# A change to a kernel

A Trainium2 kernel in raw Bass. Each change is traced through the code before it is run; then its result is given, and at the end why.

## The inputs

The reference program's inputs, by name, type and shape:

~~~text
x: float32 [6250, 64]
src: int32 [200000]
dst: int32 [200000]
edge_attr_32: float32 [200000, 32]
edge_type_4: int32 [200000]
L0_gnn_W: float32 [4, 64, 64]
L0_gnn_b: float32 [4, 64]
L0_gnn_w_ih: float32 [192, 64]
L0_gnn_w_hh: float32 [192, 64]
L0_gnn_b_ih: float32 [192]
L0_gnn_b_hh: float32 [192]
L1_gnn_W: float32 [64, 64]
L1_gnn_a: float32 [1, 128]
L3_gnn_u: float32 [16, 1]
L3_gnn_W1: float32 [97, 128]
L3_gnn_b1: float32 [128]
L3_gnn_W2: float32 [128, 64]
L3_gnn_b2: float32 [64]
~~~

## The kernel

This version passes the check below. Parts that the changes do not touch are left out, as marked.

~~~python
import concourse.bass as bass
from concourse import mybir
from contextlib import ExitStack
from itertools import count
F32 = mybir.dt.float32
BF16 = mybir.dt.bfloat16
F16 = mybir.dt.float16
F32R = mybir.dt.float32r
I32 = mybir.dt.int32
U16 = mybir.dt.uint16
U8 = mybir.dt.uint8
ALU = mybir.AluOpType
ACT = mybir.ActivationFunctionType
AX = mybir.AxisListType
P = 128
N = 6250
NB = 49
NP = NB * P
D = 64
FA = 32
KT = 4
STEPS = 4
E = 200000
EC = 1568
ET = P * EC
HID = 128
BIG = 3.4028234663852886e38
PAD = 1e38
LP, LC = 125, 1600
SW = 2048
NCOL = (E + P - 1) // P
GC = 16
NGC = (NCOL + GC - 1) // GC
COLS = KT * NP
CB = COLS // 512
SIZE_BITS = 18
TRASH = -(-NP * COLS >> SIZE_BITS) << SIZE_BITS
MARK = 1 << 29
ALL = TRASH + P * SW
LEVELS = 18
ROUNDS = 2 * (LEVELS - 11)
OFF = 1024
HQ = NP // 2
GW = 448
NG = HQ // GW
SEG = 256
NSG = SW // SEG
LIVE = -(-E // SW)
NX = -(-LIVE * NSG // P)
XR = NX * P
APART = 64
XALL = XR * NP + P * NSG * APART
UNIT = 2.0 ** 24
BPS = NB + 2
PPS = KT * NB + NX
SLAB = 49
NS = EC // SLAB
PACE = 429
LATE = 45
EXTRA_GROUP = 42
EXTRA_BLOCK = 42
LOT = 7
NL = NB // LOT
HALF = 25 * P
SPEC = 24
QW = 1568
NQ = NP // QW
assert LP * LC == E and LC <= SW and COLS % 512 == 0 and NP * COLS <= TRASH and ALL < MARK
assert NS * SLAB == EC and HQ == NG * GW and NQ * QW == NP and SPEC * P + D == HQ and KT < NX <= 2 * KT
def pieces(c):
    return KT if c <= NB else NX - KT
def walk(st):
    return list(range(BPS)) if st else [*range(NB - 4), NB, NB + 1, *range(NB - 4, NB)]
def first_pieces():
    found = []
    for st in range(STEPS):
        n = PPS * st
        for c in walk(st):
            found.append(((st, c), n))
            n += pieces(c)
    return dict(found)
FIRST_OF = first_pieces()
def piece_no(st, c, k):
    return FIRST_OF[st, c] + k
def widened_by():
    found, done = [], {"act": 0, "dve": 0}
    for n in range(STEPS * PPS):
        both = n >= FIRST_OF[0, NB - 1] or FIRST_OF[0, NB] <= n < FIRST_OF[0, NB] + NX
        who = "dve" if both and n % 2 == 0 else "act"
        done[who] += 1
        found.append((who, done[who]))
    return found
WIDENED = widened_by()
def slab_turns():
    usable = [BPS * i + c for i, first in enumerate((4, 1, 1)) for c in range(first, NB - 2)]
    scans, stores = {}, {}
    for n in range(NS):
        at = PACE * n // 100
        for q in range(2):
            scans[usable[at + q]] = (n, q)
        stores[usable[at + 1] + 1] = n
    return scans, stores
SCANS, STORES = slab_turns()
STORED_AT = {n: at for at, n in STORES.items()}
assert len(SCANS) == 2 * NS and len(STORES) == NS
GATHERED = {(11, 0): 1, (21, 42): 2}
assert all(STORED_AT[n] >= BPS * st and STORED_AT[n - 2] < BPS * (st - 1) + NB - 2 for (n, c), st in GATHERED.items())
def node_rows(tile, rows):
    even, odd = (rows.rearrange("(n t) f -> t n f", t=2)[k] for k in range(2))
    m = N // 2
    a, b = SPEC * P, D + 23 * P
    return ((tile[:, 0:SPEC, :], even[0:a, :].rearrange("(b p) f -> p b f", p=P)), (tile[0:m - a, SPEC, :], even[a:m, :]),
            (tile[D:P, SPEC, :], odd[0:D, :]), (tile[:, SPEC + 1:NB - 1, :], odd[D:b, :].rearrange("(b p) f -> p b f", p=P)),
            (tile[0:m - b, NB - 1, :], odd[b:m, :]))
class Chain:
    def __init__(self, eng, sem):
        self.eng, self.sem, self.n = eng, sem, 0
    def __call__(self, ins):
        self.n += 1
        ins.then_inc(self.sem, 1)
        self.eng.wait_ge(self.sem, self.n)
def in_turn(js):
    body, tail = js[:-2], js[-2:]
    return [(h, j) for j in body for h in range(2)] + [(h, j) for h in range(2) for j in tail]
def handed_over():
    n, at, cur, found = 0, [0, 0], [0, 0], []
    def run(order):
        nonlocal n
        for h, _ in order:
            n += 1
            at[h], cur[h] = n, 1 - cur[h]
    def both():
        nonlocal n
        n += 1
        for h in range(2):
            at[h], cur[h] = n, 1 - cur[h]
# ... lines 137 to 150 left out
TURNS, COMPARED, LAST = handed_over()
def build(nc, x, src, dst, attr, etype, W0, b0, wih, whh, bih, bhh, W1g, a1, u3, W13, b13, W23, b23, out):
    top = ExitStack()
    class Phase(ExitStack):
        def __init__(self):
            super().__init__()
            self.held = []
            self.callback(self.tidy)
        def tidy(self):
            for s in self.held:
                nc.gpsimd.sem_clear(s)
            nc.all_engine_barrier()
            for s in self.held:
                nc.release_semaphore(s)
    def sems(st, *names):
        made_here = [nc.alloc_semaphore(n) for n in names]
        st.held += made_here
        return made_here
    def dma_sems(*names):
        return [nc.alloc_semaphore(n) for n in names]
    made = count()
    def sb(st, name, shape, dt=F32):
        return st.enter_context(nc.sbuf_tensor(f"{name}_{next(made)}", shape, dt))
    ps_all = top.enter_context(nc.psum_tensor("ps_all", [P, 8 * 512], F32))
    def bank(b, n=1):
        return ps_all[:, b * 512:(b + n) * 512]
    def along(ap, n):
        p, k = ap.shape
        return ap.rearrange("p (k a) -> p k a", a=1).broadcast_to((p, k, n))
    def across(ap, k):
        p, n = ap.shape
        return ap.rearrange("p (a n) -> p a n", a=1).broadcast_to((p, k, n))
    def norm_dve(dve, link, X, feat, tiles, s_var, s_dev):
        t3, m1, v1, sd = tiles
        link(dve.tensor_reduce(m1[:, :], X, AX.X, ALU.add))
        link(dve.tensor_scalar(m1[:, :], m1[:, :], 1.0 / D, None, ALU.mult))
        link(dve.tensor_tensor(feat, X, along(m1[:, :], D), ALU.subtract))
        link(dve.tensor_tensor(t3, feat, feat, ALU.mult))
        link(dve.tensor_reduce(v1[:, :], t3, AX.X, ALU.add))
        dve.tensor_scalar(v1[:, :], v1[:, :], 1.0 / D, 1e-5, ALU.mult, ALU.add).then_inc(s_var, 1)
        dve.wait_ge(s_dev, 1)
        link(dve.reciprocal(sd[:, :], sd[:, :]))
        link(dve.tensor_scalar(feat, feat, 0.0, None, ALU.max))
        link(dve.tensor_tensor(feat, feat, along(sd[:, :], D), ALU.mult))
    def norm_act(act, tiles, s_var, s_dev):
        act.wait_ge(s_var, 1)
        act.activation(tiles[3][:, :], tiles[2][:, :], ACT.Sqrt).then_inc(s_dev, 1)
    def norm_tiles(st, tag):
        t3 = sb(st, tag + "t3", [P, NB, D])
        return [t3[:, :, :]] + [sb(st, tag + n, [P, NB]) for n in ("m1", "v1", "sd")]
    with top:
        mat_d = nc.dram_tensor("mat_d", (ALL, 1), U8).ap()
        mat = mat_d[0:NP * COLS, :].rearrange("(r c) a -> r (c a)", c=COLS)
        ext_d = nc.dram_tensor("ext_d", (XALL, 1), U8).ap()
        ext = ext_d[0:XR * NP, :].rearrange("(r c) a -> r (c a)", c=NP)
        msg_d = nc.dram_tensor("msg_d", (NP * KT, D), F32).ap()
        csum_d = nc.dram_tensor("csum_d", (NP * NP + P, 1), F32).ap()
        csum = csum_d[0:NP * NP, :].rearrange("(r c) a -> r (c a)", c=NP)
        edge_d = nc.dram_tensor("edge_d", (NP * NP + P, 1), U8).ap()
        edges = edge_d[0:NP * NP, :].rearrange("(r c) a -> r (c a)", c=NP)
        base_d = nc.dram_tensor("base_d", (NP, NP), F16).ap()
        F_d = nc.dram_tensor("F_d", (NP, D), F32).ap()
        key2_d = nc.dram_tensor("key2_d", (P * SW,), I32).ap()
        exF_d = nc.dram_tensor("exF_d", (3, NSG, P), F32).ap()
        exT_d = nc.dram_tensor("exT_d", (XR,), I32).ap()
        exC_d = nc.dram_tensor("exC_d", (XR,), F32).ap()
        seg_d = nc.dram_tensor("seg_d", (ET, 2 * FA), F32).ap()
        car_d = nc.dram_tensor("car_d", (P, 2 * FA), F32).ap()
        dot_d = nc.dram_tensor("dot_d", (NP,), F32).ap()
        dot3_d = nc.dram_tensor("dot3_d", (3, NP), BF16).ap()
# ... lines 221 to 231 left out
        X = sb(top, "X", [P, NB, D])
        core = ExitStack()
        G = sb(core, "G", [P, NP])
        with Phase() as ph:
# ... lines 236 to 272 left out
            RZ = [flat[:, k * 2 * GW:(k + 1) * 2 * GW].rearrange("p (k n) -> p k n", k=2) for k in range(2)]
# ... lines 274 to 277 left out
            MK = [flat[:, 512 + k * (QW // 4):512 + (k + 1) * (QW // 4)].bitcast(U8) for k in range(2)]
# ... lines 279 to 303 left out
            def slot(k, n, dt=F32):
                return ring[:, k, :].bitcast(dt)[:, 0:n]
# ... lines 306 to 310 left out
            S = ring[:, 5:7, :].rearrange("p k n -> p (k n)").bitcast(F32).rearrange("p (b f) -> p b f", f=2 * D)
# ... lines 312 to 315 left out
            CS = [R1[:, k * QW:(k + 1) * QW] for k in range(2)]
# ... lines 317 to 324 left out
            SUMMED = {piece_no(0, c, KT - 1): c for c in range(NB)}
            block = ph.enter_context(nc.Block())
            def turned(b, h):
                return bank(4 * b + 2 * h, 2)
            def widened(eng, n):
                who, nth = WIDENED[n]
                eng.wait_ge(s_cva if who == "act" else s_cvd, nth)
            def widen_ready(eng, n):
                eng.wait_ge(s_ld[n % 4], 16 * (n // 4 + 1))
                if n >= 6:
                    eng.wait_ge(s_us, n - 5)
            def rz_of(st, j):
                if j % 3 < 2:
                    return RZ[j % 3]
                free = ring[:, (PPS * (st + 1) - 2) % 6, :].bitcast(F32)
                return free[:, 0:2 * GW].rearrange("p (k n) -> p k n", k=2)
            def contracted(st, eng):
                eng.wait_ge(s_us, PPS * (st + 1))
            def block_of(st, c):
                return BPS * (st - 1) + c
# ... lines 345 to 362 left out
                def extra_placed():
                    pool.wait_ge(s_exo, 1)
                    pool.wait_ge(s_zx, 16 * 4)
                    for j in range(NSG):
                        pool.indirect_dma_start(ext_d, bass.IndirectOffsetOnAxis(i8["place"][:, j:j + 1], 0),
                                                one8[:, :], None).then_inc(s_xs, 16)
                def gathered(st):
                    if st == 0:
                        pool.wait_ge(s_ext, 32)
                    n = NB * (st + 1)
                    for k in range(3):
                        pool.wait_ge(s_td[k], 16 * ((n + 2 - k) // 3))
                    for g in range(NX):
                        pool.indirect_dma_start(te[:, g, :], None, msg_d,
                                                bass.IndirectOffsetOnAxis(exT[:, g:g + 1], 0)).then_inc(s_te, 16)
# ... lines 378 to 479 left out
                def sorting(n):
                    for t in range(ROUNDS):
                        for h in range(2):
                            at, cur = TURNS[t][h]
                            pe.wait_ge(s_cx[n], at)
                            to = turned(t % 2, h)
                            for a in range(8):
                                col = (8 * h + a) * P
                                mm = pe.transpose(to[:, a * P:(a + 1) * P], Xb[cur][:, col:col + P], ident[:, :])
                            mm.then_inc(s_pt[n], 1)
# ... lines 490 to 521 left out
                def product(c, to):
                    at = slice(c * P, (c + 1) * P)
                    if c == SPEC:
                        pe.matmul(to[0:D, :], G[:, c * P:c * P + D], Wt[0][:, :], start=True, stop=True)
                        pe.matmul(to[D:P, :], G[:, c * P + D:(c + 1) * P], Wt[1][:, :], start=True, stop=True).then_inc(s_tm, 1)
                    else:
                        pe.matmul(to, G[:, at], Wt[c > SPEC][:, :], start=True, stop=True).then_inc(s_tm, 1)
                def pair(n, lhsT, j, first):
                    for h in range(2):
                        mm = pe.matmul(accs[h * D:(h + 1) * D, j, 0:GW], lhsT,
                                       ring[:, n % 6, h * HQ + j * GW:h * HQ + (j + 1) * GW], start=first, stop=True,
                                       skip_group_check=True)
                    return mm
# ... lines 535 to 550 left out
                def contract_extra(st, c):
                    pe.wait_ge(s_m3, st + 1)
                    for k in range(pieces(c)):
                        n = piece_no(st, c, k)
                        widened(pe, n)
                        for m in range(3):
                            for j in range(NG):
                                mm = pair(n, T3e[:, KT * (c - NB) + k, m * D:(m + 1) * D], j, False)
                        mm.then_inc(s_us, 1)
# ... lines 560 to 575 left out
                def begun(st):
                    if st:
                        pe.wait_ge(s_tt, NG * st - 1)
                        pe.wait_ge(s_h, NG * (st - 1) + 1)
                    product(0, psT)
                    pe.wait_ge(s_tc, NB * (st + 1) + 1)
                    product(1, psT)
                    if st:
                        pe.wait_ge(s_tt, NG * st)
# ... lines 585 to 672 left out
                def msgs_out(st, c):
                    b = NB * st + c
                    act.wait_ge(s_tc, (NB if st else 0) + b + 1)
                    act.dma_start(msg_d[c * P * KT:(c + 1) * P * KT, :].rearrange("(p k) d -> p (k d)", k=KT),
                                  t32[:, b % 3, :]).then_inc(s_td[b % 3], 16)
                converted = 0
                def upto(last):
                    nonlocal converted
                    while converted <= last:
                        n = converted
                        if WIDENED[n][0] == "act":
                            widen_ready(act, n)
                            two, to = (z.rearrange("p (t n) -> p t n", t=2) if k else z.rearrange("p (n t) -> p t n", t=2)
                                       for k, z in enumerate((raw[:, n % 4, :], ring[:, n % 6, :].bitcast(U16))))
                            act.activation(to[:, 0, :], two[:, 0, :], ACT.Copy)
                            act.activation(to[:, 1, :], two[:, 1, :], ACT.Copy).then_inc(s_cva, 1)
                        converted += 1
# ... lines 690 to 704 left out
                def first_step():
                    for c in walk(0):
                        n = piece_no(0, c, 0)
                        upto(n + pieces(c) - 1)
                        if c < LATE:
                            upto(n + KT)
                            sums_out(c, 0, NQ // 2)
                            upto(n + KT + 1)
                            sums_out(c, NQ // 2, NQ)
                        elif c < NB - 1:
                            sums_out(c, 0, NQ)
# ... lines 716 to 736 left out
                    def sigmoids(j):
                        act.wait_ge(s_gt, NG * st + j + 1)
                        if j >= 3:
                            act.wait_ge(s_h, NG * st + j - 2)
                        for k in range(2):
                            sg = act.activation(rz_of(st, j)[:, k, :], bank(4 * (j % 2) + k)[:, 0:GW], ACT.Sigmoid,
                                                bias=gb[:, k:k + 1])
                        sg.then_inc(s_sg, 1)
# ... lines 745 to 780 left out
                    def half(buf, h):
                        return Xb[buf][:, h * 1024:(h + 1) * 1024]
                    def ended(ins, halves):
                        nonlocal done
                        done += 1
                        ins.then_inc(s_cx[n], 1)
                        for h in halves:
                            at[h], cur[h] = done, 1 - cur[h]
                    def ready(h):
                        if at[h]:
                            dve.wait_ge(s_cx[n], at[h])
                    def plain(h, j):
                        a, b = (half(k, h).rearrange("p (o t d) -> p o t d", t=2, d=1 << j) for k in (cur[h], 1 - cur[h]))
                        ready(h)
                        dve.tensor_tensor(b[:, :, 0, :], a[:, :, 0, :], a[:, :, 1, :], ALU.min)
                        ended(dve.tensor_tensor(b[:, :, 1, :], a[:, :, 0, :], a[:, :, 1, :], ALU.max), [h])
# ... lines 797 to 810 left out
                    def whole_stage():
                        for h in range(2):
                            ready(h)
                        a, b = (Xb[k].rearrange("p (t d) -> p t d", t=2) for k in (cur[0], 1 - cur[0]))
                        dve.tensor_tensor(b[:, 0, :], a[:, 0, :], a[:, 1, :], ALU.min)
                        ended(dve.tensor_tensor(b[:, 1, :], a[:, 0, :], a[:, 1, :], ALU.max), (0, 1))
# ... lines 817 to 864 left out
                def odd_negated():
                    odd = Xb[0].rearrange("p (c t) -> p c t", t=2)[:, :, 1]
                    link(dve.tensor_scalar(odd, odd, -1.0, None, ALU.mult))
# ... lines 868 to 900 left out
                def ends(tile, at=SEG - 1):
                    return tile[:, 0:SW].rearrange("p (j s) -> p j s", s=SEG)[:, :, at]
# ... lines 903 to 1000 left out
                def upto(last):
                    nonlocal converted
                    while converted <= last:
                        n = converted
                        if WIDENED[n][0] == "dve":
                            widen_ready(dve, n)
                            two, to = raw[:, n % 4, :].bitcast(U16), ring[:, n % 6, :].bitcast(U16)
                            dve.tensor_scalar(to[:, 0:HQ], two, 255, None, ALU.bitwise_and)
                            dve.tensor_scalar(to[:, HQ:NP], two, 8, None, ALU.logical_shift_right).then_inc(s_cvd, 1)
                        converted += 1
# ... lines 1011 to 1025 left out
                def message_extra(st):
                    if st == 0:
                        dve.wait_ge(s_ext, 32)
                    dve.wait_ge(s_te, 16 * NX * (st + 1))
                    link(dve.tensor_tensor(te, te, along(exC[:, :], D), ALU.mult))
                    link(dve.tensor_copy(T3e[:, :, 0:D], te))
                    link(dve.tensor_tensor(re, te, T3e[:, :, 0:D], ALU.subtract))
                    link(dve.tensor_copy(T3e[:, :, D:2 * D], re))
                    dve.tensor_tensor(T3e[:, :, 2 * D:3 * D], re, T3e[:, :, D:2 * D], ALU.subtract).then_inc(s_m3, 1)
# ... lines 1035 to 1066 left out
                def row_sums(c):
                    dve.wait_ge(s_csm, (c + 1) * NQ)
                    dve.tensor_reduce(cn_src[:, c:c + 1], rs[:, :], AX.X, ALU.add).then_inc(s_csr, 1)
                    dve.wait_ge(s_csr, c + 1)
                def last_sums(o):
                    n = (NB - 1) * NQ + o
                    if o:
                        dve.wait_ge(s_cso[(o - 1) % 2], 16 * ((n + 1) // 2))
                    for h in range(4):
                        at = all4[:, o * QW + h * sumW:o * QW + (h + 1) * sumW]
                        ad = dve.scalar_tensor_tensor(CSlast[:, h * sumW:(h + 1) * sumW], at, 0.0, at, ALU.mult, ALU.add,
                                                      accum_out=rs[:, 4 * o + h:4 * o + h + 1])
                    ad.then_inc(s_csm, 1)
                    if o == NQ - 1:
                        row_sums(NB - 1)
                def early(c):
                    dve.wait_ge(s_tm, c + 1)
                    if c >= 3:
                        dve.wait_ge(s_td[c % 3], 16 * (c // 3))
                    dve.tensor_tensor(t32[:, c % 3, :], psE[c % 2], biasB[:, :], ALU.add).then_inc(s_tc, 1)
# ... lines 1087 to 1110 left out
                    dve.tensor_copy(i1["to"][:, :], i1["spare"][:, :])
# ... lines 1112 to 1131 left out
                    def before(j):
                        g, rz, to = bank(4 * (j % 2) + 2, 2), rz_of(st, j), tt[j % 2]
                        dve.wait_ge(s_sg, NG * st + j + 1)
                        link(dve.scalar_tensor_tensor(to[:, :], g[:, 512:512 + GW], gb[:, 3:4], rz[:, 0, :], ALU.add, ALU.mult))
                        dve.tensor_tensor(to[:, :], g[:, 0:GW], to[:, :], ALU.add).then_inc(s_tt, 1)
                    def after(j):
                        d, n, rz = tt[j % 2], nn[j % 2], rz_of(st, j)
                        dve.wait_ge(s_tn, NG * st + j + 1)
                        for rows, at in halves:
                            sub = dve.tensor_tensor(d[rows, :], G[rows, at + j * GW:at + (j + 1) * GW], n[rows, :], ALU.subtract)
                        link(sub)
                        link(dve.tensor_tensor(d[:, :], d[:, :], rz[:, 1, :], ALU.mult))
                        for rows, at in halves:
                            add = dve.tensor_tensor(G[rows, at + j * GW:at + (j + 1) * GW], d[rows, :], n[rows, :], ALU.add)
                        link(add)
                        dve.sem_inc(s_h, 1)
# ... lines 1148 to 1192 left out
            def _(sp):
                sp.wait_ge(s_c, 1)
                for tile, rows in node_rows(X, x):
                    sp.dma_start(tile, rows).then_inc(s_ld, 16)
# ... lines 1197 to 1260 left out
        with ExitStack() as late:
            H = sb(late, "H", [P, NB, D])
            a_s = sb(late, "a_s", [P, 2, NB])
            with Phase() as ph:
# ... lines 1265 to 1268 left out
                S = sb(ph, "S", [P, NB, 2 * D])
# ... lines 1270 to 1289 left out
                def _(pool):
                    pool.memset(raw[:, :], 0.0).then_inc(s_z, 1)
                    pool.memset(S[:, :, 0:D], 0.0).then_inc(s_z, 1)
                @block.sync
                def _(sp):
                    sp.wait_ge(s_z, 2)
                    sp.dma_start(raw[0:D, D:2 * D], W1g).then_inc(s_ld, 16)
                    sp.dma_start(ar[:, :], a1).then_inc(s_ld, 16)
                    sp.wait_ge(s_back, 2)
                    sp.dma_start(car_d, carS[:, :]).then_inc(s_car, 16)
                    sp.wait_ge(s_cut, 1)
                    sp.dma_start(dot_d.rearrange("(b p) -> b p", p=P), row[:, :]).then_inc(s_dot, 16)
                    sp.dma_start(dot3_d.rearrange("k (b p) -> b k p", p=P), cut[:, :, :]).then_inc(s_dot, 16)
                    sp.wait_ge(s_dot, 32)
                    sp.wait_ge(s_car, 16)
# ... lines 1305 to 1333 left out
                def _(act):
                    norm_act(act, tiles, s_var, s_dev)
                    for i in range(NL):
                        act.wait_ge(s_t, i + 1)
                        if i >= 2:
                            act.wait_ge(s_h, i - 1)
                        act.activation(stT[:, i % 2, :, :], pst[i % 2][:, 0:LOT, :], ACT.Copy).then_inc(s_c, 1)
# ... lines 1341 to 1380 left out
            PC = [(j * 512, 512, 2) for j in range(6)] + [(6 * 512, P, 1)]
            accs = bank(0, 7).rearrange("p (b n) -> p b n", b=7)
            def accumulated(pe, lhsT, tile, first, lo=0, hi=7):
                for j in range(lo, min(hi, 7)):
                    at, n, k = PC[j]
                    for h in range(k):
                        mm = pe.matmul(accs[h * D:(h + 1) * D, j, 0:n], lhsT, tile[:, h * HALF + at:h * HALF + at + n],
                                       start=first, stop=True, skip_group_check=True)
                return mm
            def copied_out(act, O):
                for j, (at, n, k) in enumerate(PC):
                    cp = act.activation(O[0:k * D, at:at + n], accs[0:k * D, j, 0:n], ACT.Copy)
                return cp
            def turned_out(pe, O, s_on, s_tn):
                for j in range(25):
                    g = j // 4
                    if j % 4 == 0 and g >= 2:
                        pe.wait_ge(s_on, g - 1)
                    k = P if j < 24 else D
                    mm = pe.transpose(bank(g % 2)[:, (j % 4) * P:(j % 4) * P + k], O[0:k, j * P:(j + 1) * P], ident[0:k, 0:k])
                    if j % 4 == 3 or j == 24:
                        mm.then_inc(s_tn, 1)
            def nodes_out(dve, to, s_tn, s_on):
                for g in range(7):
                    dve.wait_ge(s_tn, g + 1)
                    n = 4 if g < 6 else 1
                    v = bank(g % 2).rearrange("p (k m) -> p k m", m=P)
                    cp = dve.tensor_copy(to[:, g * 4:g * 4 + n, :], v[:, 0:n, 0:D])
                    if n == 4:
                        cp = dve.tensor_copy(to[:, 25 + g * 4:25 + g * 4 + n, :], v[:, 0:n, D:2 * D])
                    cp.then_inc(s_on, 1)
                dve.wait_ge(s_on, 7)
            with Phase() as ph:
                NC = 3
# ... lines 1415 to 1420 left out
                C = [sb(ph, f"C{k}", [P, NP]) for k in range(NC)]
                M = [sb(ph, f"M{k}", [P, NP], U8) for k in range(2)]
                L = [sb(ph, f"L{k}", [P, NP]) for k in range(2)]
# ... lines 1424 to 1430 left out
                HD = [sb(ph, f"HD{k}", [P, D]) for k in range(2)]
                O = C[1]
# ... lines 1433 to 1435 left out
                NU = 12
                NE = NU + 1
                FROM = NU // 2 * 896
# ... lines 1439 to 1441 left out
                UNITS = {NU - 5: ((1, 0),), NU - 3: ((1, 1),), NU - 1: ((1, 6), (1, 2)), 0: ((2, 3),), 2: ((2, 4),), 4: ((2, 5),)}
                def piece(k):
                    at = k // 2 * 896 + k % 2 * 384
                    return slice(at, at + (512 if k % 2 else 384))
                def parts3(k):
                    g, at = k // 5, piece(k // 5 * 5).start
                    return slice(32 * g, 32 * g + 3), slice(piece(k).start - at, piece(k).stop - at)
# ... lines 1449 to 1455 left out
                    def weights(s):
                        if s >= NC:
                            sp.wait_ge(s_mm, s - NC + 1)
                        sp.dma_start(C[s % NC][:, :], csum[s * P:(s + 1) * P, :]).then_inc(s_ld[s % NC], 16)
# ... lines 1460 to 1499 left out
                            dve.wait_ge(s_e, s * NE + (NE if k else 7))
                            dve.scalar_tensor_tensor(c, L[s % 2][:, part], 1.0, c, ALU.min, ALU.mult,
                                                     accum_out=den[:, k:k + 1]).then_inc(s_pr, 1)
                        dve.wait_ge(s_pr, 2 * s + 2)
                        link(dve.scalar_tensor_tensor(den1[:, :], den[:, 0:1], den[:, 1:2], least[:, :], ALU.add, ALU.max))
                        link(dve.reciprocal(rden[:, :], den1[:, :]))
                        if s >= 2:
                            dve.wait_ge(s_mm, s - 1)
                        dve.tensor_scalar(HD[s % 2][:, :], H[:, s, :], rden[:, 0:1], None, ALU.mult).then_inc(s_hd, 1)
                    largest(0)
                    for s in range(NB):
                        if s + 1 < NB:
                            largest(s + 1)
                        weighted(s)
                    nodes_out(dve, left, s_tn, s_on)
                    dve.tensor_scalar(below, left, 0.0, None, ALU.min).then_inc(s_m, 1)
                    link(dve.scalar_tensor_tensor(X[:, :, :], left, 0.0, X[:, :, :], ALU.max, ALU.add))
                    dve.wait_ge(s_x, 1)
                    dve.scalar_tensor_tensor(X[:, :, :], below, -1.0, X[:, :, :], ALU.add, ALU.add)
                @block.scalar
                def _(act):
                    def positive(n):
                        s, k = divmod(n, NU)
                        if k == 0:
                            act.wait_ge(s_b, s + 1)
                            if s >= 2:
                                act.wait_ge(s_last, s - 1)
                        if n >= 2:
                            act.wait_ge(s_e, (n - 2) // NU * NE + (n - 2) % NU + 2)
                        act.activation(room[k % 2], ad[:, piece(k)], ACT.Relu, bias=as8[:, s:s + 1],
                                       scale=0.8).then_inc(s_r, 1)
                    def powered(n):
                        s, k = divmod(n, NU)
                        act.wait_ge(s_u, n + 1)
                        act.activation(L[s % 2][:, piece(k)], room[k % 2], ACT.Exp,
                                       bias=bias[s % 2][:, 0:1]).then_inc(s_e, 1)
                    for n in range(NB * NU):
                        if n % NU == 0:
                            positive(n)
                            s = n // NU
                            act.wait_ge(s_lk, s + 1)
                            act.activation(L[s % 2][:, wide], L[s % 2][:, wide], ACT.Exp, bias=biasW[s % 2][:, 0:1],
                                           scale=0.2).then_inc(s_e, 1)
                        if n % NU < NU - 1:
                            positive(n + 1)
                        powered(n)
                    act.wait_ge(s_mm, NB)
                    copied_out(act, O).then_inc(s_o, 1)
                    act.wait_ge(s_m, 1)
                    act.activation(below, below, ACT.Exp).then_inc(s_x, 1)
                @block.tensor
                def _(pe):
                    pe.wait_ge(s_one, 1)
                    pe.wait_ge(s_rd, 16 + 16 * NB3)
                    pe.matmul(bank(6), ones3[0:3, :], ad3[0:3, 0:512], start=True, stop=True)
                    pe.matmul(bank(7), ones3[0:3, :], ad3[0:3, 0:512], start=True, stop=True).then_inc(s_clr, 1)
                    for s in range(NB + 2):
                        for k in range(NU):
                            if s < NB:
                                pe.wait_ge(s_r, s * NU + k + 1)
                                rows, cols = parts3(k)
                                pe.matmul(room[k % 2], ones3[rows, :], ad3[rows, cols], start=False, stop=True,
                                          skip_group_check=True).then_inc(s_u, 1)
                            if k not in UNITS:
                                continue
                            for behind, j in UNITS[k]:
                                b = s - behind
                                if not 0 <= b < NB:
                                    continue
                                if j == 0:
                                    pe.wait_ge(s_hd, b + 1)
                                if j == 6:
                                    pe.wait_ge(s_e, min(s * NE + k + 1, NB * NE))
                                mm = accumulated(pe, HD[b % 2][:, :], C[b % NC], b == 0 and j < 6, j, j + 1)
                                if j == 6:
                                    mm.then_inc(s_last, 1)
                                if j == 5:
                                    mm.then_inc(s_mm, 1)
                    pe.wait_ge(s_o, 1)
                    turned_out(pe, O, s_on, s_tn)
            with Phase() as ph:
                NC, NW = 9, 3
                s_ld = sems(ph, *(f"s_load{k}" for k in range(NC)))
                (s_exl, s_exi, s_fd, s_fs, s_te, s_wa, s_wd, s_us, s_te3) = sems(ph, *("s_" + n for n in (
                    "extin", "extindex", "featready", "featstored", "extfeat", "widenedact", "wideneddve", "unitused", "extparts")))
                (s_v, s_var, s_dev, s_f, s_ev, s_tn, s_on, s_wt, s_bt, s_b, s_f3, s_t, s_c, s_h, s_r, s_u, s_x, s_sum,
                 s_out) = sems(ph, *("s_" + n for n in (
                     "dve", "var", "dev", "feat", "bankout", "turned", "nodes", "weights", "bias", "biases", "features",
                     "turned3", "sbuf3", "hidden", "relu", "updates", "added", "summed", "output")))
                (s_g, s_k) = dma_sems("s_gathered", "s_carried")
                tiles = norm_tiles(ph, "s_")
                cg = tiles[0]
                F = H
                C = [sb(ph, f"C{k}", [P, HALF], F16) for k in range(NC)]
                W = [sb(ph, f"W{k}", [P, HALF]) for k in range(NW)]
                FR = sb(ph, "FR", [P, NB, 2 * D])
                O = sb(ph, "O", [P, HALF])
                te, te2 = (sb(ph, n, [P, NX, D]) for n in ("te", "te2"))
                TR = sb(ph, "TR", [P, NX, 2 * D])
                exI = sb(ph, "exI", [P, NX], I32)
                exN = sb(ph, "exN", [P, NX])
                MIDDLE, SOON = 42, 7
                NU = NB + NX
                units = [(h, kind, s) for h in range(2) for kind, s in (
                    [("block", s) for s in range(MIDDLE)] + [("extra", g) for g in range(NX)] +
                    [("block", s) for s in range(MIDDLE, NB)])]
                AHEAD = NW - 1
                BANKS = [[(j * 512, 512) for j in range(6)] + [(6 * 512, P)], [(j * 512, 512) for j in range(6)]]
                K3 = 3 * FA
                M4 = 4
                NM = (NB + M4 - 1) // M4
                FROM = NU + 14
                sg = sb(ph, "sg", [P, NB, K3])
                has = sb(ph, "has", [P, NB])
                rc = sb(ph, "rc", [P, NB])
                w1 = sb(ph, "w1", [K3, HID])
                ur = sb(ph, "ur", [1, 1])
                wu = sb(ph, "wu", [1, HID])
                br = sb(ph, "br", [1, HID])
                w2 = sb(ph, "w2", [HID, D])
                b2r = sb(ph, "b2r", [1, D])
                b2b = sb(ph, "b2b", [P, D])
                b1c = sb(ph, "b1c", [HID, 1])
                stT = sb(ph, "stT", [K3, M4, P])
                hd = sb(ph, "hd", [P, M4, P])
                psm = bank(7)
                wide = psm.rearrange("p (k m) -> p k m", m=P)
                slim = psm[:, 0:M4 * D].rearrange("p (k m) -> p k m", m=D)
                block = ph.enter_context(nc.Block())
                def by_act(u):
                    return u % 2 == 0 or units[u][1] == "extra"
                def widened_of(u):
                    who = by_act(u)
                    return (s_wa if who else s_wd), sum(by_act(v) == who for v in range(u + 1))
                def many(n):
                    return min(M4, NB - n * M4)
                @block.gpsimd
                def _(pool):
                    for b in range(NB):
                        pool.indirect_dma_start(sg[:, b, 0:2 * FA], None, seg_d,
                                                bass.IndirectOffsetOnAxis(endI[:, b:b + 1], 0)).then_inc(s_g, 16)
                    pool.wait_ge(s_exi, 1)
                    pool.wait_ge(s_fs, 16)
                    for g in range(NX):
                        pool.indirect_dma_start(te[:, g, :], None, F_d,
                                                bass.IndirectOffsetOnAxis(exI[:, g:g + 1], 0)).then_inc(s_te, 16)
                    pool.wait_ge(s_f, 2)
                    for b in range(NB):
                        pool.indirect_dma_start(cg[:, b, :], None, car_d,
                                                bass.IndirectOffsetOnAxis(rowI[:, b:b + 1], 0)).then_inc(s_k, 16)
                @block.sync
                def _(sp):
                    for u, (h, kind, s) in enumerate(units):
                        if u >= NC:
                            sem, nth = widened_of(u - NC)
                            sp.wait_ge(sem, nth)
                        if kind == "extra":
                            sp.dma_start(C[u % NC][:, :].bitcast(U8)[:, 0:NP], ext[s * P:(s + 1) * P, :]).then_inc(s_ld[u % NC], 16)
                        else:
                            hi = min((h + 1) * HALF, NP)
                            sp.dma_start(C[u % NC][:, 0:hi - h * HALF], base_d[s * P:(s + 1) * P, h * HALF:hi]).then_inc(s_ld[u % NC], 16)
                        if u == NC - 1:
                            for dst_ap, src_ap in ((w1[:, :], W13[0:K3, :]), (wu[:, :], W13[K3:K3 + 1, :]), (w2[:, :], W23),
                                                   (br[:, :], b13.rearrange("(a n) -> a n", a=1)), (ur[:, :], u3[0:1, :]),
                                                   (b2r[:, :], b23.rearrange("(a n) -> a n", a=1))):
                                sp.dma_start(dst_ap, src_ap).then_inc(s_wt, 16)
                    for n, (tile, rows) in enumerate(node_rows(X, out)):
                        sp.wait_ge(s_sum, 1 if n < 3 else 2)
                        sp.dma_start(rows, tile).then_inc(s_out, 16)
                    sp.wait_ge(s_out, 16 * 5)
                @block.vector
                def _(dve):
                    link = Chain(dve, s_v)
                    def widen(u):
                        if u >= len(units) or by_act(u):
                            return
                        n = sum(k for _, k in BANKS[units[u][0]])
                        dve.wait_ge(s_ld[u % NC], 16 * (u // NC + 1))
                        if u >= NW:
                            dve.wait_ge(s_us, u - NW + 1)
                        dve.tensor_copy(W[u % NW][:, 0:n].bitcast(F32R), C[u % NC][:, 0:n].bitcast(U16)).then_inc(s_wd, 1)
                    def split(to, own, rest):
                        link(dve.tensor_scalar(rest.bitcast(I32), own.bitcast(I32), 12, 12, ALU.logical_shift_right,
                                               ALU.logical_shift_left))
                        dve.tensor_copy(to[:, :, 0:D].bitcast(F32R), rest)
                        return dve.tensor_tensor(to[:, :, D:2 * D].bitcast(F32R), own, rest, ALU.subtract)
                    def nodes_in(g, lo, v):
                        n = min(4, 25 - lo if lo < 25 else NB - lo)
                        for part in range(2):
                            at = v[:, 0:n, part * D:(part + 1) * D]
                            ad = link(dve.tensor_tensor(X[:, lo:lo + n, :], X[:, lo:lo + n, :], at, ALU.add))
                        dve.sem_inc(s_on, 1)
                    norm_dve(dve, link, X[:, :, :], F[:, :, :], tiles, s_var, s_dev)
                    dve.sem_inc(s_fd, 1)
                    widen(1)
                    for lot in (slice(0, SOON), slice(SOON, NB)):
                        split(FR[:, lot, :], F[:, lot, :], tiles[0][:, lot, :]).then_inc(s_f, 1)
                    dve.wait_ge(s_f, 2)
                    for i in range(len(units)):
                        widen(i + AHEAD)
                        if i == 1:
                            dve.wait_ge(s_exl, 32)
                            dve.tensor_scalar(exI[:, :], exI[:, :], 2, None, ALU.arith_shift_right).then_inc(s_exi, 1)
                        elif i == 9:
                            dve.wait_ge(s_bt, 1)
                            dve.tensor_copy(b1c[:, :], psm[:, 0:1])
                            dve.tensor_copy(b2b[:, :], psm[:, 8:8 + D]).then_inc(s_b, 1)
                            dve.wait_ge(s_b, 1)
                        elif i == 11:
                            link(dve.tensor_tensor(X[:, :, :], X[:, :, :], across(b2b[:, :], NB), ALU.add))
                        elif i == 13:
                            dve.tensor_scalar(has[:, :], cn_src[:, :], 1.0, None, ALU.min)
                            link(dve.tensor_scalar(rc[:, :], cn_src[:, :], 1.0, None, ALU.max))
                            link(dve.reciprocal(rc[:, :], rc[:, :]))
                        elif i == MIDDLE - 4:
                            dve.wait_ge(s_te, 16 * NX)
                            link(dve.tensor_tensor(te[:, :, :], te[:, :, :], along(exN[:, :], D), ALU.mult))
                            split(TR[:, :, :], te[:, :, :], te2[:, :, :]).then_inc(s_te3, 1)
                        elif i == NU - 1:
                            dve.wait_ge(s_us, NU)
                            for j in (1, 3, 5):
                                at, n = BANKS[0][j]
                                dve.tensor_copy(O[:, at:at + n], accs[:, j, 0:n]).then_inc(s_ev, 1)
                        elif i == NU + 1:
                            dve.wait_ge(s_g, 16 * NB)
                            dve.wait_ge(s_k, 16 * NB)
                            link(dve.tensor_tensor(cg[:, :, 0:FA], cg[:, :, 0:FA], along(cross[:, :], FA), ALU.mult))
                        elif i == NU + 2:
                            link(dve.tensor_tensor(cg[:, :, FA:2 * FA], cg[:, :, FA:2 * FA], along(cross[:, :], FA), ALU.mult))
                        elif i == NU + 3:
                            link(dve.tensor_scalar(cross[:, :], cross[:, :], 1.0, BIG, ALU.subtract, ALU.mult))
                            link(dve.tensor_tensor(sg[:, :, 0:FA], sg[:, :, 0:FA], cg[:, :, 0:FA], ALU.add))
                        elif i == NU + 4:
                            link(dve.tensor_tensor(cg[:, :, FA:2 * FA], cg[:, :, FA:2 * FA], along(cross[:, :], FA), ALU.add))
                        elif i == NU + 5:
                            link(dve.tensor_tensor(sg[:, :, FA:2 * FA], sg[:, :, FA:2 * FA], cg[:, :, FA:2 * FA], ALU.max))
                        elif i == NU + 6:
                            link(dve.tensor_tensor(sg[:, :, 0:2 * FA], sg[:, :, 0:2 * FA], along(has[:, :], 2 * FA), ALU.mult))
                        elif i == NU + 7:
                            link(dve.tensor_tensor(sg[:, :, 2 * FA:K3], sg[:, :, 0:FA], along(rc[:, :], FA), ALU.mult))
                            dve.sem_inc(s_f3, 1)
                        g = i - NU - 3
                        if 0 <= g < 7:
                            dve.wait_ge(s_tn, g + 1)
                            nodes_in(g, g * 4, wide)
                        n, part = divmod(i - FROM, 3)
                        if part == 2 and 0 <= n < NM:
                            lot = slice(n * M4, n * M4 + many(n))
                            dve.wait_ge(s_u, n + 1)
                            dve.tensor_tensor(X[:, lot, :], X[:, lot, :], slim[:, 0:many(n), :], ALU.add).then_inc(s_x, 1)
                            if n == 6:
                                dve.wait_ge(s_x, n + 1)
                                dve.sem_inc(s_sum, 1)
                    for g in range(6):
                        dve.wait_ge(s_tn, 8 + g)
                        nodes_in(g, 25 + g * 4, bank(g).rearrange("p (k m) -> p k m", m=P))
                    dve.wait_ge(s_x, NM)
                    dve.sem_inc(s_sum, 1)
                @block.scalar
                def _(act):
                    act.dma_start(exI[:, :], exT_d.rearrange("(g r) -> r g", r=P), allow_slow_non_contiguous=True).then_inc(s_exl, 16)
                    act.dma_start(exN[:, :], exC_d.rearrange("(g r) -> r g", r=P), allow_slow_non_contiguous=True).then_inc(s_exl, 16)
                    norm_act(act, tiles, s_var, s_dev)
                    def widen(u):
                        if u >= len(units) or not by_act(u):
                            return
                        h, kind, s = units[u]
                        act.wait_ge(s_ld[u % NC], 16 * (u // NC + 1))
                        if u >= NW:
                            act.wait_ge(s_us, u - NW + 1)
                        to = W[u % NW]
                        if kind == "block":
                            n = sum(k for _, k in BANKS[h])
                            act.activation(to[:, 0:n].bitcast(F32R), C[u % NC][:, 0:n].bitcast(U16), ACT.Copy).then_inc(s_wa, 1)
                            return
                        two = C[u % NC][:, :].bitcast(U8)[:, 0:NP].rearrange("p (n t) -> p t n", t=2)
                        if h == 0:
                            act.activation(to[:, 0:HQ].bitcast(F32R), two[:, 0, :], ACT.Copy)
                            act.activation(to[:, HQ:HALF].bitcast(F32R), two[:, 1, 0:HALF - HQ], ACT.Copy).then_inc(s_wa, 1)
                        else:
                            act.activation(to[:, 0:NP - HALF].bitcast(F32R), two[:, 1, HALF - HQ:HQ], ACT.Copy).then_inc(s_wa, 1)
                    widen(0)
                    act.wait_ge(s_fd, 1)
                    act.dma_start(F_d.rearrange("(b p) d -> p b d", p=P), F[:, :, :]).then_inc(s_fs, 16)
                    for i in range(len(units)):
                        widen(i + AHEAD)
                        if i == NU - 1:
                            act.wait_ge(s_us, NU)
                            for j in (0, 2, 4, 6):
                                at, n = BANKS[0][j]
                                act.activation(O[:, at:at + n], accs[:, j, 0:n], ACT.Copy).then_inc(s_c, 1)
                        n, part = divmod(i - FROM, 3)
                        if 0 <= n < NM and part == 0:
                            act.wait_ge(s_t, n + 1)
                            act.activation(stT[:, 0:many(n), :], wide[0:K3, 0:many(n), :], ACT.Copy).then_inc(s_c, 1)
                        elif 0 <= n < NM and part == 1:
                            act.wait_ge(s_h, n + 1)
                            act.activation(hd[:, 0:many(n), :], wide[:, 0:many(n), :], ACT.Relu, bias=b1c[:, 0:1]).then_inc(s_r, 1)
                    act.wait_ge(s_us, 2 * NU)
                    for j in range(6):
                        at, n = BANKS[1][j]
                        act.activation(O[:, at:at + n], accs[:, j, 0:n], ACT.Copy).then_inc(s_c, 1)
                @block.tensor
                def _(pe):
                    def perceptron(j):
                        n, part = divmod(j, 3)
                        if not 0 <= n < NM:
                            return
                        if part == 0:
                            if n == 0:
                                pe.wait_ge(s_f3, 1)
                                pe.wait_ge(s_on, 7)
                            else:
                                pe.wait_ge(s_x, n)
                            for k in range(many(n)):
                                mm = pe.transpose(wide[0:K3, k, :], sg[:, n * M4 + k, :], ident[:, :])
                            mm.then_inc(s_t, 1)
                        elif part == 1:
                            pe.wait_ge(s_c, 4 + n + 1)
                            for k in range(many(n)):
                                mm = pe.matmul(wide[:, k, :], w1[:, :], stT[:, k, :], start=True, stop=True)
                            mm.then_inc(s_h, 1)
                        else:
                            pe.wait_ge(s_r, n + 1)
                            for k in range(many(n)):
                                mm = pe.matmul(slim[:, k, :], hd[:, k, :], w2[:, :], start=True, stop=True)
                            mm.then_inc(s_u, 1)
                    def turned(lo, to):
                        for k in range(min(4, 25 - lo if lo < 25 else NB - lo)):
                            at = (lo % 25 + k) * P
                            mm = pe.transpose(to[:, k * P:(k + 1) * P], O[:, at:at + P], ident[:, :])
                        mm.then_inc(s_tn, 1)
                    pe.wait_ge(s_f, 1)
                    for u, (h, kind, s) in enumerate(units):
                        if u == SOON:
                            pe.wait_ge(s_f, 2)
                        if u == 8:
                            pe.wait_ge(s_wt, 6 * 16)
                            pe.matmul(psm[:, 0:1], br[:, :], ones[0:1, 0:1], start=True, stop=False)
                            pe.matmul(psm[:, 0:1], wu[:, :], ur[:, :], start=False, stop=True)
                            pe.matmul(psm[:, 8:8 + D], ones[0:1, :], b2r[:, :], start=True, stop=True).then_inc(s_bt, 1)
                        if kind == "extra" and h == s == 0:
                            pe.wait_ge(s_te3, 1)
                        sem, nth = widened_of(u)
                        pe.wait_ge(sem, nth)
                        two = FR[:, s, :] if kind == "block" else TR[:, s, :]
                        for j, (at, n) in enumerate(BANKS[h]):
                            if u == NU:
                                if j % 2:
                                    pe.wait_ge(s_ev, j // 2 + 1)
                                else:
                                    pe.wait_ge(s_c, j // 2 + 1)
                            mm = pe.matmul(accs[:, j, 0:n], two.bitcast(F32R), W[u % NW][:, at:at + n].bitcast(F32R),
                                           start=u % NU == 0, stop=True, skip_group_check=True)
                        mm.then_inc(s_us, 1)
                        g = u - NU - 2
                        if 0 <= g < 7:
                            if g == 0:
                                pe.wait_ge(s_c, 4)
                                pe.wait_ge(s_b, 1)
                            else:
                                pe.wait_ge(s_on, g)
                            turned(g * 4, psm)
                        perceptron(u - FROM)
                    for g in range(6):
                        pe.wait_ge(s_c, 4 + NM + g + 1)
                        turned(25 + g * 4, bank(g))
_INS = ["x", "src", "dst", "edge_attr_32", "edge_type_4", "L0_gnn_W", "L0_gnn_b", "L0_gnn_w_ih", "L0_gnn_w_hh",
        "L0_gnn_b_ih", "L0_gnn_b_hh", "L1_gnn_W", "L1_gnn_a", "L3_gnn_u", "L3_gnn_W1", "L3_gnn_b1", "L3_gnn_W2",
        "L3_gnn_b2"]
def kernel(**inputs):
    import numpy as np
    import concourse.bacc as bacc
    from concourse.bass_utils import run_bass_kernel_spmd
    nc = bacc.Bacc("TRN2", target_bir_lowering=False, num_devices=1)
    arrays, args = {}, []
    for name in _INS:
        a = np.ascontiguousarray(inputs[name])
        arrays[f"in_{name}"] = a
        args.append(nc.dram_tensor(f"in_{name}", a.shape, mybir.dt.from_np(a.dtype), kind="ExternalInput").ap())
    args.append(nc.dram_tensor("out_x", (N, D), F32, kind="ExternalOutput").ap())
    build(nc, *args)
    r = run_bass_kernel_spmd(nc, [arrays], core_ids=[0])
    return r.results[0]["out_x"]
~~~

## The check

Each version is built for the chip and then run in the instruction-level simulator with its race detector on. The run must end, and the outputs must be finite and agree with the reference within bounds. A version can fail by a data race, a semaphore race, a deadlock, NaN or inf, wrong values, a read of memory that it has not written, or a refusal by the build. The simulator fills memory that was never written with NaN and refuses most reads of bytes that still belong to an earlier tile.

## Change 1, to the kernel above

~~~diff
--- before.py
+++ after.py
@@ -1627,7 +1627,7 @@
                 slim = psm[:, 0:M4 * D].rearrange("p (k m) -> p k m", m=D)
                 block = ph.enter_context(nc.Block())
                 def by_act(u):
-                    return u % 2 == 0 or units[u][1] == "extra"
+                    return u % 2 == 0 or units[u][1] == "extra" or u < NU
                 def widened_of(u):
                     who = by_act(u)
                     return (s_wa if who else s_wd), sum(by_act(v) == who for v in range(u + 1))
@@ -1779,6 +1779,7 @@
                         else:
                             act.activation(to[:, 0:NP - HALF].bitcast(F32R), two[:, 1, HALF - HQ:HQ], ACT.Copy).then_inc(s_wa, 1)
                     widen(0)
+                    widen(1)
                     act.wait_ge(s_fd, 1)
                     act.dma_start(F_d.rearrange("(b p) d -> p b d", p=P), F[:, :, :]).then_inc(s_fs, 16)
                     for i in range(len(units)):
~~~

### Trace

1. The diff in order. Hunk one: `by_act(u)` gains `or u < NU`, so every first-half unit is widened on the Scalar engine. It touches `W[0..2]`, `C[0..8]`, the counts on `s_wa` and `s_wd`, and every caller of `widened_of` (`sp`, `pe`). Hunk two: the Scalar stream gains `widen(1)` after `widen(0)`, touching `C[1]`, `W[1]`, `s_ld[1]` and `s_wa`.

2. Constants. `LIVE` = ceil(200000/2048) = 98 and `NSG` = 8, so 784 segments give `NX` = 7. In this phase `NU = NB + NX` = 56 and there are 112 units. `NU = 12` in the earlier phase is rebound by `NU = NB + NX` before `by_act` is defined or called, so `u < NU` covers exactly h = 0.

3. Is every unit widened exactly once? Scalar calls are 0, 1, then `widen(i + AHEAD)` with `AHEAD` = 2, covering 2 to 111; values past the end return. Vector calls are `widen(1)`, then 2 onward, and `if u >= len(units) or by_act(u): return` drops 0 to 55. Unit 57 is its first. Without hunk two unit 1 would have no owner; with it no unit is missed or doubled.

4. Counts. `widened_of(0)` is (`s_wa`, 1), `widened_of(1)` is (`s_wa`, 2), `widened_of(55)` is (`s_wa`, 56), `widened_of(56)` is (`s_wa`, 57), and `widened_of(57)` is (`s_wd`, 1). Each Scalar branch increments once, on its last activation, in unit order. The Trainium skill's PSUM page calls the ScalarE queue strict FIFO, so the nth increment belongs to the nth unit. Sync and Tensor take their numbers from the same function.

5. Can `W` be overwritten while read? Unit 3 writes `W[0]` after `act.wait_ge(s_us, 1)`, unit 30 writes it after `s_us` 28, and unit 55 writes `W[1]` after 53. In each case unit u-3 has ended. The first three units have no earlier reader here. Unit 57 on Vector writes `W[0]` after `s_us` 55, so unit 54's matmuls, and through them its Scalar write, lie behind it.

6. `C` slots: load 9 waits for `s_wa` 1 before replacing `C[0]`, and load 57 waits for `widened_of(48)`, an extra unit. Vector's first load wait is `s_ld[3]` at 16 * 7 = 112. The earlier increments on slot 3 were each waited for by Scalar before the next load could be issued, so that wait meets one set only.

7. Could the early `widen(1)` close a cycle? It waits for `s_ld[1]` at 16; Sync issues loads 0 to 8 with no wait. Then `s_fd` comes from Vector, which by then needs only `s_var`/`s_dev`, and `norm_act` precedes both widenings. `s_fs` follows and frees the feature gather.

8. Vector now runs ahead with no `s_us` pacing. At i = 1 it waits for `s_exl` 32, from DMAs issued at the head of Scalar. At i = 9 it waits for `s_bt`, from Tensor at u = 8, which needs units 0 to 7 on `s_wa`, `s_f` 2 (already given) and `s_wt` 96. Scalar supplies those units without any Vector result after `s_f` 2. At i = 38 it waits for `s_te` 112, fed by `s_exi` and `s_fs`, and gives `s_te3`; Tensor asks for it at u = 42. No loop closes.

9. Did a removed wait protect other data? `b1c` and `b2b` read bank 7 after `s_bt`, and Tensor's next bank-7 write waits for `s_b`. The update of `X` at i = 11 meets no other user; output DMAs wait for `s_sum`. `cg` goes to the gathers only after `s_f` 2 and returns through `s_k`. `te` is read after `s_te`. Reads of `accs` at i = 55 have their own `s_us` 56. All hold without the pacing.

10. The half boundary: at i = 54 Scalar widens 56 after `s_us` 54; at i = 55 it copies banks 0, 2, 4, 6 while Vector widens 57 and copies 1, 3, 5. Tensor's unit 56 waits per bank for `s_c` or `s_ev`. Unit 58 follows Scalar's copies and needs only its load and `s_us` 56. Progress continues.

11. Operands: odd blocks use the form even blocks use, `C[...].bitcast(U16)` into an F32R view of `W`, n = 3200 = `HALF`, matching the loaded slice 0:3200. Small integers copy exactly in fp32, provided `base_d`'s hidden writer keeps its contents; the diff leaves that alone.

12. Weighing: no fault survives. The riskiest new access is Scalar's `widen(1)` and the odd widenings that follow, closed by `act.wait_ge(s_us, u - NW + 1)` and the matching `s_wa` numbers. The forecast is a pass, with more load on Scalar as the cost.

Verdict before the run: it passes the check (chance of passing: 94 in 100).

### Result

The version passed the check. It also gave the right result on a Trainium2 chip.

## Why change 1 passed

A near version read memory that it had not written, or went out of bounds:

~~~text
RuntimeError: Attempt to read data for sbuf tensor W1_153 (id: 159) accessed memory that's potentially conflicting with
  - C2_116 (line 173, 
~~~

From that version to this one:

~~~diff
--- before.py
+++ after.py
@@ -1780,4 +1780,5 @@
                             act.activation(to[:, 0:NP - HALF].bitcast(F32R), two[:, 1, HALF - HQ:HQ], ACT.Copy).then_inc(s_wa, 1)
                     widen(0)
+                    widen(1)
                     act.wait_ge(s_fd, 1)
                     act.dma_start(F_d.rearrange("(b p) d -> p b d", p=P), F[:, :, :]).then_inc(s_fs, 16)
~~~

The easiest break is ownership of unit 1. Once `u < NU` is in `by_act`, Vector's `widen(1)` returns at once, and Scalar's loop calls `widen(i + AHEAD)` with `AHEAD` = 2, so it starts at unit 2. The added `widen(1)` on Scalar is the only call that fills `W[1]` first. It waits for `s_ld[1]` at 16 and makes the second `s_wa` increment, which is the number `widened_of(1)` gives Tensor.

The near version lacks that line. Nobody widens unit 1, but unit 2's increment brings `s_wa` to 2, so Tensor's wait passes and its matmul reads an unwritten `W[1]`. The message names exactly this: `W1_153`, over bytes still belonging to `C2_116`. By the numbering that is likely the C2 of the preceding phase, since this phase's C tiles are made just before its W tiles. Had the read been allowed, the counts would stay one short to the end; not run.

Reuse is held by `act.wait_ge(s_us, u - NW + 1)`: unit 4 returns to `W[1]` only after `s_us` 2.

The rule comes from the code: a count names a unit only if every earlier unit of that engine was widened. The message confirms the unwritten read. The chip run of this version was right too.

The trace in hindsight. The forecast was right. Step 3 decided it: it ran Scalar's calls as 0, 1, then 2 to 111, and noted that "Without hunk two unit 1 would have no owner", which the near run bears out. Step 4 tied the `s_wa` numbers to unit order, and step 5 closed the reuse of the three `W` slots. Recounting gives `NX` = 7, `NU` = 56, 112 units, `s_wa` 57 for unit 56, `s_us` 55 before unit 57, and 112 on `s_ld[3]`. Step 11 rested in part on the writer of `base_d`, which the printed code leaves out. The pass settles that doubt for the simulator, and the chip run gave the right result.

To carry over. When a unit's work moves to another engine by a predicate, check that the new engine's calls outside the loop cover the first units as the old one's did, because a counting semaphore lets the next unit's increment stand in for a skipped one.
